# A change to a kernel

A Trainium2 kernel in Tile. Each change is traced through the code before it is run; then its result is given, and at the end why.

## The kernel

This version passes the check below. Parts that the changes do not touch are left out, as marked.

~~~python
from contextlib import ExitStack
import concourse.bass as bass
import concourse.tile as tile
from concourse import mybir
from concourse.bass import ts
from concourse.masks import make_identity
from concourse._compat import with_exitstack
F32 = mybir.dt.float32
BF16 = mybir.dt.bfloat16
F16 = mybir.dt.float16
I32 = mybir.dt.int32
AF = mybir.ActivationFunctionType
ALU = mybir.AluOpType
AX = mybir.AxisListType
PSUM = bass.MemoryType.PSUM
DRAM = bass.MemoryType.DRAM
SP = mybir.EngineType.SP
LN_EPS = 1e-5
DEN_EPS = 1e-8
FLT_MAX = 3.4028234663852886e38
@with_exitstack
def rwkv_moe_block(
# ... lines 23 to 42 left out
):
    nc = tc.nc
    P = 128
    B, T, C = x.shape
    E, _, H = w1.shape
    K = 2
    NC = C // P
    NH = H // P
    TB = 512
    NS = TB // P
    NTOK = B * T
    NB = NTOK // TB
    BPS = T // TB
    NT = NTOK // P
    NU = K * NT + E - 1
    NPAIR = K * NT // 2
    NSING = NU - 2 * NPAIR
    NRARE = 2
    NW = NPAIR + NSING
    NFULL = -((E * (2 * P - 1) - K * NTOK) // (2 * P))
    ROW = C + 2 * E
    HT = NT // 2
    EW = 32
    x_rows = x.rearrange("b t d -> (b t) d")
    x_t = x.rearrange("b (n p) d -> p (b n) d", p=P)
    out_rows = out.rearrange("b t d -> (b t) d")
    out_t = out.rearrange("b (n p) d -> p (b n) d", p=P)
    const = ctx.enter_context(tc.tile_pool(name="const", bufs=1))
    dram = ctx.enter_context(tc.tile_pool(name="dram", bufs=1, space=DRAM))
    small = ctx.enter_context(tc.tile_pool(name="small", bufs=2))
    w1_own = ctx.enter_context(tc.tile_pool(name="w1_own", bufs=1))
    kvr_pool = ctx.enter_context(tc.tile_pool(name="kvr", bufs=NB // 2))
    ps_h = ctx.enter_context(tc.tile_pool(name="ps_h", bufs=2, space=PSUM))
    ps_y = ctx.enter_context(tc.tile_pool(name="ps_y", bufs=2, space=PSUM))
    ps_a = ctx.enter_context(tc.tile_pool(name="ps_a", bufs=2, space=PSUM))
    ps_t = ctx.enter_context(tc.tile_pool(name="ps_t", bufs=2, space=PSUM))
    table = dram.tile([NTOK, ROW], F32, name="table")
    acc = dram.tile([NTOK + 2 * P, C], F32, name="acc")
    rare = dram.tile([NTOK + 2 * P, C], F32, name="rare")
    table_t = table.rearrange("(n p) r -> p n r", p=P)
    rare_t = rare[0:NTOK, :].rearrange("(n p) d -> p n d", p=P)
    acc_t = acc[0:NTOK, :].rearrange("(n p) d -> p n d", p=P)
    projecting = ctx.enter_context(ExitStack())
    mixes = projecting.enter_context(tc.tile_pool(name="mixes", bufs=6))
    routing = ctx.enter_context(ExitStack())
    xa_pool = routing.enter_context(tc.tile_pool(name="xa", bufs=1))
    rout = routing.enter_context(tc.tile_pool(name="rout", bufs=1))
    fronts = routing.enter_context(ExitStack())
    rpool = fronts.enter_context(tc.tile_pool(name="rpool", bufs=2, side="right"))
    order = ctx.enter_context(tc.manual_schedule())
    xts = []
    def load_x(b):
        t = rpool.tile([P, NS, C], F32, tag="x", bufs=NB - 1, name=f"x_{b}")
        if b:
            nc.sync.dma_start(t, x_t[:, ts(b, NS), :])
        else:
            for i in range(NS):
                (nc.sync, nc.scalar)[i % 2].dma_start(t[:, i, :], x_t[:, i, :])
        xts.append(t)
    load_x(0)
    br_bc = const.tile([P, E], F32, name="br_bc")
    nc.vector.memset(br_bc, 0.0)
    NV = 6
    rows = rpool.tile([NV * NC, P], F32, bufs=1, name="rows")
    b1_rows = rpool.tile([E * NH, P], F32, bufs=1, name="b1_rows")
# ... lines 108 to 117 left out
    def load_w():
        nm, src = next(sources)
        t = const.tile([P, NC, C], F32, name=nm)
        nc.sync.dma_start(t, src.rearrange("(c p) o -> p c o", p=P))
        attn_w.append(t)
# ... lines 123 to 126 left out
    early = rpool.tile([P, 1], F32, bufs=1, name="early")
# ... lines 128 to 132 left out
    wr_sb = const.tile([P, NC, EW], F32, name="wr_sb")
# ... lines 134 to 140 left out
    ident = const.tile([P, P], F32, name="ident")
    make_identity(nc, ident)
    idle = rpool.tile([P, TB], BF16, bufs=1, name="idle")
    nc.vector.memset(idle, 0.0)
    xaTs = [None] * NB
    xaTs[0] = xa_pool.tile([P, NC, TB + 1], F32, name="xaT_0")
    nc.gpsimd.memset(xaTs[0][:, :, 0:1], 0.0)
    power = rout.tile([P, HT], F32, name="power")
    nc.vector.memset(power, -0.5)
    place = rout.tile([P, 2], F32, name="place")
    nc.gpsimd.iota(
        place, [[NPAIR, 2]], base=0, channel_multiplier=1, allow_small_or_imprecise_dtypes=True
    )
    CH = 8
    def ramp(nm, n):
        t = rout.tile([P, n, 2], F16, name=nm)
        nc.gpsimd.iota(
            t, [[1, n], [0, 2]], base=0, channel_multiplier=0,
            allow_small_or_imprecise_dtypes=True,
        )
        return t
    lo_iota, hi_iota = ramp("lo_iota", P), ramp("hi_iota", NU)
    at_pair = rout.tile([P, 1], F32, name="at_pair")
    at_unit = place[:, 1:2]
    wlim = rout.tile([P, 2 * E], F32, name="wlim")
    nc.vector.memset(wlim, 1.0)
    nc.vector.memset(wlim[:, E - 1 : E], float(1 - E))
    offs = rout.tile([P, 2], F32, name="offs")
    nc.vector.memset(offs, 0.0)
    held = rout.tile([P, 2, 2 * E], F32, name="held")
    nc.vector.memset(held, 0.0)
    prio = rout.tile([P, NT, E], F32, name="prio")
    for e in range(E):
        nc.vector.memset(prio[:, :, e : e + 1], float(E - e))
    den_eps = const.tile([P, 1], F32, name="den_eps")
    nc.vector.memset(den_eps, DEN_EPS)
    ones = const.tile([P, P], BF16, name="ones")
    nc.vector.memset(ones, 1.0)
    restart = rout.tile([P, E, NT], F32, name="restart")
    nc.vector.memset(restart, 1.0)
    nc.vector.memset(restart[:, :, 0:1], 0.0)
    restart3 = rout.tile([P, 3, E], F32, name="restart3")
    nc.vector.memset(restart3, 1.0)
    nc.vector.memset(restart3[:, :, 0:1], 0.0)
    rr_all = rout.tile([P, NT], F32, name="rr_all")
    ve_all = rout.tile([P, NT], F32, name="ve_all")
    sd2 = const.tile([P, NT], F32, name="sd2")
    sps = [ps_y.tile([P, HT, EW], F32, tag="py", name=f"sp{h}") for h in range(2)]
    rrs, mrrs = [None] * NB, [None] * NB
    def mk(nm, shape):
        return rpool.tile(shape, F32, bufs=1, name=nm)
    NORMED = (0, 1, 4, 5, 6, 7)
    def stats(b):
        st, mv = mk(f"st_{b}", [P, NS, 6]), mk(f"mv_{b}", [P, NS, 2])
        mean, var = mv[:, :, 0], mv[:, :, 1]
        at = ts(b, NS)
        rrs[b] = rr_all[:, at]
        w, mrr = mk(f"w_{b}", [P, NS]), None
        for half in ((0, 1), (2, 3)) if b == 0 else (range(NS),):
            for i in half:
                nc.vector.bn_stats(st[:, i, :], xts[b][:, i, :])
            for i in half:
                nc.vector.bn_aggr(mv[:, i, :], st[:, i, :])
            g = slice(half[0], half[-1] + 1)
            nc.gpsimd.tensor_scalar(
                w[:, g], var[:, g], 1.0 + LN_EPS, LN_EPS * LN_EPS, ALU.mult, ALU.add
            )
            nc.gpsimd.tensor_tensor(rrs[b][:, g], w[:, g], power[:, g], ALU.pow)
        if b not in NORMED:
            less_mean, mrr = mk(f"less_mean_{b}", [P, NS]), mk(f"mrr_{b}", [P, NS])
            nc.gpsimd.tensor_scalar(less_mean, mean, -1.0, 0.0, ALU.mult, ALU.add)
            nc.gpsimd.tensor_tensor(mrr, less_mean, rrs[b], ALU.mult)
        nc.gpsimd.tensor_scalar(ve_all[:, at], var, LN_EPS, 0.0, ALU.add, ALU.add)
        mrrs[b] = (mean, mrr)
    def divisors(half):
        at = slice(half * HT, (half + 1) * HT)
        nc.gpsimd.tensor_tensor(rs[:, at], ve_all[:, at], power, ALU.pow)
    def undivided():
        inv_rr = rt("inv_rr", (P, NT))
        nc.vector.reciprocal(inv_rr, rr_all)
        nc.vector.tensor_tensor(sd2, rs, inv_rr, ALU.mult)
    x2s = [None] * NB
    def normed(b):
        xt = xts[b]
        mean, mrr = mrrs[b]
        x2 = x2s[b] = rpool.tile([P, NS, C], F32, tag="x2", bufs=3, name=f"x2_{b}")
        for t in range(NS):
            r = rrs[b][:, t : t + 1]
            if t or b in NORMED:
                nc.vector.tensor_scalar(
                    x2[:, t, :], xt[:, t, :], mean[:, t : t + 1], r, ALU.subtract, ALU.mult
                )
            else:
                nc.scalar.activation(
                    x2[:, t, :], xt[:, t, :], AF.Identity, bias=mrr[:, t : t + 1], scale=r
                )
        nc.sync.dma_start(table_t[:, ts(b, NS), 0:C], x2)
    def follow(b):
        if b > 0 and b % BPS:
            nc.gpsimd.tensor_copy(xaTs[b][:, :, 0:1], xaTs[b - 1][:, :, TB : TB + 1])
        elif b > 0:
            nc.gpsimd.memset(xaTs[b][:, :, 0:1], 0.0)
    x2Ts = [None] * NB
    def turned(b):
        x2 = x2s[b]
        x2T = x2Ts[b] = rpool.tile([P, NC, TB], F32, tag="x2T", name=f"x2T_{b}")
        if b:
            xaTs[b] = xa_pool.tile([P, NC, TB + 1], F32, name=f"xaT_{b}")
        xaT = xaTs[b]
        tps = []
        if b == 0:
            m = mixes.tile([P, NC, TB], F32, tag="mix", name="mix0_0")
            nc.vector.tensor_tensor(m[:, :, 0], vecs(5), vecs(1), ALU.mult)
            blends[0].append(m)
        for c in range(NC):
            tp = ps_t.tile([P, TB], F32, tag="pt", name=f"tp_{b}_{c}")
# ... lines 257 to 281 left out
    def turned_on():
        for c in range(NC):
            nc.vector.tensor_copy(x2Ts[0][:, c, :], first_tps[c])
    blends = [[] for _ in range(NB)]
    s8s = [None] * NB
    def scored(b):
        p8 = ps_a.tile([P, P], F32, tag="pa", name=f"p8_{b}")
        for c in range(NC):
            for t in range(NS):
                nc.tensor.matmul(
                    p8[t * EW : (t + 1) * EW, :], wr_sb[:, c, :], x2Ts[b][:, c, ts(t, P)],
                    start=(c == 0), stop=(c == NC - 1), skip_group_check=True,
                    tile_position=(0, t * EW),
                )
        s8s[b] = rpool.tile([P, P], F32, tag="s8", name=f"s8_{b}")
        nc.scalar.copy(s8s[b], p8)
    def routed(b):
        i = b * NS % HT
        sp = sps[b * NS // HT][:, i : i + NS, :]
        nc.tensor.transpose(sp.rearrange("p t e -> p (t e)"), s8s[b], ident)
    BY_DX = (1, 2)
    ahead = []
    def parts(b, i):
        m = mixes.tile([P, NC, TB], F32, tag="mix", name=f"mix{i}_{b}")
        for c in range(NC):
            nc.scalar.activation(
                m[:, c, :], xaTs[b][:, c, 0:TB], AF.Copy, scale=unmixed[:, i, c : c + 1]
            )
            if c == NC - 1:
                ahead.append(m)
            yield
    def weighted(b, i):
        for _ in parts(b, i):
            pass
    def preparer():
        for b in range(max(BY_DX) + 1, NB):
            for i in range(3):
                yield from parts(b, i)
    preparing = preparer()
    def blender():
        for b in range(NB):
            now, last = xaTs[b][:, :, 1 : TB + 1], xaTs[b][:, :, 0:TB]
            if b in BY_DX:
                dx = rpool.tile([P, NC, TB], F32, tag="dx", bufs=1, name=f"dx_{b}")
                nc.vector.tensor_tensor(dx, now, last, ALU.subtract)
            for i in range(3) if b else (1, 2):
                if b in BY_DX:
                    m = mixes.tile([P, NC, TB], F32, tag="mix", name=f"mix{i}_{b}")
# ... lines 330 to 343 left out
    def mix(n):
        for _ in range(n):
            next(blending)
    kvr = [None] * NB
    NFIRST, WITHOUT = 9, (16, 17)
    def pieces():
        done = 0
        for b in range(NB):
            pool = kvr_pool if b < NB // 2 else kvr_late
            kvr[b] = pool.tile([P, 3, NC, TB], F32, tag="kvr", name=f"kvr_{b}")
            for i, (w, f, sign) in enumerate(
                ((wk_sb, AF.Exp, 1.0), (wv_sb, AF.Copy, 1.0), (wrr_sb, AF.Exp, -1.0))
            ):
                for o in range(NC):
                    m = blends[b][i]
                    p = ps_a.tile([P, TB], F32, tag="pa", name=f"p{i}_{b}_{o}")
# ... lines 360 to 369 left out
    def some(n):
        for _ in range(n):
            next(projected)
    def rt(nm, shape=(P, NT, E), dtype=F32, tag=None):
        return rout.tile(list(shape), dtype, tag=tag or nm, name=nm)
# ... lines 375 to 379 left out
    def bt(ap, n=NT):
        return ap.unsqueeze(2).to_broadcast([P, n, E])
    def be(ap):
        return ap.unsqueeze(2).to_broadcast([P, E, NT])
    def first_best(s, m, h):
        nc.vector.tensor_reduce(m, s, AX.X, ALU.max)
        nc.vector.tensor_tensor(cand, s, bt(m), ALU.is_equal)
        nc.vector.tensor_tensor(cand, cand, prio, ALU.mult)
        nc.vector.tensor_reduce(top, cand, AX.X, ALU.max)
        nc.vector.tensor_tensor(h, cand, bt(top), ALU.is_equal)
# ... lines 390 to 407 left out
    warm = ps_h.tile([P, TB], F32, tag="ph", name="warm")
    def keep_warm(n):
        for _ in range(n):
            nc.tensor.matmul(warm, idle[:, 0:P], idle, start=True, stop=True)
# ... lines 412 to 414 left out
    colp = ps_t.tile([P, NV * NC], F32, tag="pt", name="colp")
    nc.tensor.transpose(colp, rows, ident[: NV * NC, : NV * NC])
    cols = const.tile([P, NV * NC], F32, name="cols")
    nc.scalar.copy(cols, colp)
    b1_cols = const.tile([P, E * NH], F32, name="b1_cols")
    b1cols = dram.tile([E, P, NH], F32, name="b1cols")
    def vecs(i):
        return cols[:, i * NC : (i + 1) * NC]
    def vec(i, c):
        return cols[:, i * NC + c : i * NC + c + 1]
    td = const.tile([P, NC], F32, name="td")
    unmixed = const.tile([P, 3, NC], F32, name="unmixed")
# ... lines 427 to 429 left out
    first_by = const.tile([P, 2, NC], F32, name="first_by")
# ... lines 431 to 434 left out
    upper = const.tile([P, P], BF16, name="upper")
    nc.gpsimd.memset(upper, 1.0)
    nc.gpsimd.affine_select(
        out=upper, in_=upper, compare_op=ALU.is_gt, fill=0.0, base=0,
        pattern=[[1, P]], channel_multiplier=-1,
    )
    e_iota = rout.tile([P, E], F32, name="e_iota")
    nc.gpsimd.iota(
        e_iota, [[1, E]], base=0, channel_multiplier=0, allow_small_or_imprecise_dtypes=True
    )
    token = rout.tile([P, NT], F16, name="token")
    for i in range(2):
        nc.gpsimd.iota(
            token[:, i * HT : (i + 1) * HT], [[P, HT]], base=(-NTOK // 2, 1)[i],
            channel_multiplier=1, allow_small_or_imprecise_dtypes=True,
        )
    rest_row = rout.tile([P, NU], F32, name="rest_row")
    nc.gpsimd.iota(
        rest_row[:, 0 : NU - 1].rearrange("p (a b) -> p a b", b=2), [[0, NU // 2], [P, 2]],
        base=NTOK, channel_multiplier=1, allow_small_or_imprecise_dtypes=True,
    )
    nc.gpsimd.iota(
        rest_row[:, NU - 1 : NU], [[0, 1]], base=NTOK, channel_multiplier=1,
        allow_small_or_imprecise_dtypes=True,
    )
    less = rout.tile([P, NU], F32, name="less")
    nc.gpsimd.tensor_scalar(less, rest_row, float(-NTOK // 2), 0.0, ALU.add, ALU.add)
    zero = rpool.tile([P, C], F32, bufs=1, name="zero")
    nc.gpsimd.memset(zero, 0.0)
# ... lines 464 to 495 left out
    for i in range(2):
        nc.sync.dma_start(acc[NTOK + i * P : NTOK + (i + 1) * P, :], zero)
    some(1)
    normed(4)
# ... lines 500 to 537 left out
    b1p = ps_t.tile([P, E * NH], F32, tag="pt", name="b1p")
# ... lines 539 to 549 left out
    kvr_late = ctx.enter_context(tc.tile_pool(name="kvr_late", bufs=NB // 2, side="right"))
    some(6)
    pre = ps_t.tile([P, 2, E * NT], F32, tag="pt", name="pre")
# ... lines 553 to 567 left out
    )
    ni = rt("ni", (P, 3, E), I32)
    nc.vector.tensor_copy(ni[:, 0, :], cum[:, :, NT - 1])
    rank = rt("rank", (P, E, NT))
    rank_flat = rank.rearrange("p e t -> p (e t)")
    nc.vector.tensor_tensor(rank_flat, cum_flat, pre[:, 1, :], ALU.subtract)
    nc.vector.tensor_scalar(ni[:, 1, :], ni[:, 0, :], 8, None, ALU.logical_shift_right)
    nc.vector.tensor_scalar(ni[:, 2, :], ni[:, 0, :], 2 * P - 1, None, ALU.bitwise_and)
    nc.vector.tensor_tensor(rank_flat, rank_flat, pre[:, 0, :], ALU.add)
    fhs = rt("fhs", (P, 3, E))
    rem = rt("rem", (P, E))
    nc.vector.tensor_copy(fhs[:, 0, :], ni[:, 1, :])
    nc.vector.tensor_copy(rem, ni[:, 2, :])
    g1 = rt("g1", (P, NT))
    nc.vector.reciprocal(g1, tot)
    nc.vector.tensor_scalar(fhs[:, 1, :], rem, float(P + 1), None, ALU.is_ge)
    nc.vector.scalar_tensor_tensor(
        fhs[:, 2, :], rem, 1.0, fhs[:, 1, :], ALU.is_ge, ALU.subtract
    )
    fcum = rt("fcum", (P, 3, E))
    nc.vector.tensor_tensor_scan(
        fcum.rearrange("p a e -> p (a e)"), restart3.rearrange("p a e -> p (a e)"),
        fhs.rearrange("p a e -> p (a e)"), 0.0, ALU.mult, ALU.add,
    )
    fbef = rt("fbef", (P, 3, E))
    nc.vector.tensor_tensor(fbef, fcum, fhs, ALU.subtract)
    full = fcum[:, 0, E - 1 : E]
    base_h = rt("base_h", (P, E))
    nc.vector.tensor_scalar(base_h, fbef[:, 1, :], full, float(2 * P), ALU.add, ALU.mult)
    pairs = rt("pairs", (P, 1))
    nc.vector.tensor_tensor(pairs, full, fcum[:, 1, E - 1 : E], ALU.add)
    pairs_p = rt("pairs_p", (P, 1))
    nc.vector.tensor_scalar(pairs_p, pairs, float(P), None, ALU.mult)
    at_s = rt("at_s", (P, E))
    nc.vector.tensor_scalar(at_s, fbef[:, 2, :], pairs, float(P), ALU.add, ALU.mult)
    base_s = rt("base_s", (P, E))
    nc.vector.tensor_scalar(base_s, at_s, float(NPAIR * P), pairs_p, ALU.min, ALU.max)
    nc.vector.tensor_tensor(base_s, base_s, at_s, ALU.add)
    base_f = rt("base_f", (P, E))
    nc.vector.tensor_scalar(base_f, fbef[:, 0, :], float(2 * P), None, ALU.mult)
    thr = rt("thr", (P, E))
    nc.vector.tensor_scalar(thr, fhs[:, 0, :], float(2 * P), None, ALU.mult)
    nc.vector.tensor_tensor(base_h, base_h, base_s, ALU.subtract)
    nc.vector.tensor_tensor(base_h, base_h, fhs[:, 1, :], ALU.mult)
    nc.vector.tensor_tensor(base_h, base_h, base_s, ALU.add)
    delta = rt("delta", (P, E))
    nc.vector.scalar_tensor_tensor(
        delta, fcum[:, 0, :], float(-2 * P), base_h, ALU.mult, ALU.add
    )
    some(1)
    pos = rt("pos", (P, E, NT), tag="cand")
    nc.vector.tensor_tensor(pos, rank, be(thr), ALU.is_ge)
    nc.vector.tensor_tensor(pos, pos, be(delta), ALU.mult)
    nc.vector.tensor_tensor(pos, pos, rank, ALU.add)
    nc.vector.tensor_tensor(pos, pos, be(base_f), ALU.add)
    mix(2)
    some(1)
# ... lines 625 to 631 left out
    nc.gpsimd.tensor_copy(rw[:, :, E : 2 * E], bt(sd2))
    nc.sync.dma_start(table_t[:, :, C:ROW], rw)
    posk = rt("posk", (P, K, NT))
    for k, h in enumerate((hot1, hot2)):
        at = rt(f"at{k}", tag=("score", "rest")[k])
        nc.vector.tensor_tensor(at, pos.rearrange("p e t -> p t e"), h, ALU.mult)
        nc.vector.tensor_reduce(posk[:, k, :], at, AX.X, ALU.add)
    posi = rt("posi", (P, K * NT), I32)
    nc.vector.tensor_copy(posi, posk.rearrange("p k t -> p (k t)"))
    half = rt("half", (P, 2, K * NT), I32)
    nc.vector.tensor_scalar(half[:, 0, :], posi, P - 1, None, ALU.bitwise_and)
    nc.vector.tensor_scalar(half[:, 1, :], posi, 7, None, ALU.logical_shift_right)
    lohi = rt("lohi", (P, 2, K * NT), F16)
    nc.vector.tensor_copy(lohi, half)
# ... lines 646 to 648 left out
    whose_i = const.tile([P, NW], I32, name="whose_i")
    rarely = const.tile([P, 1], I32, name="rarely")
    mine = const.tile([P, NW, E], F32, name="mine")
    whose = ps_t.tile([P, NW], F32, tag="pt", name="whose")
    def experts_of_places():
        nc.vector.tensor_scalar(
            at_pair, place[:, 0:1], 0.5, float(NPAIR // 2), ALU.mult, ALU.add
        )
        nc.vector.tensor_copy(offs[:, 1:2], full)
        nc.vector.tensor_tensor(at_pair, at_pair, place[:, 0:1], ALU.min)
        lim = rt("lim", (P, 2, E))
        nc.vector.tensor_tensor(
            lim, fcum[:, 0:2, :], offs.unsqueeze(2).to_broadcast([P, 2, E]), ALU.add
        )
        nc.vector.scalar_tensor_tensor(
            held[:, 0, :], lim.rearrange("p a e -> p (a e)"), at_pair, wlim,
            ALU.is_le, ALU.mult,
        )
        before_s = rt("before_s", (P, 1))
        nc.vector.tensor_scalar(before_s, pairs, float(NPAIR), pairs, ALU.max, ALU.add)
        nth = rt("nth", (P, 1))
        nc.vector.tensor_tensor(nth, at_unit, before_s, ALU.subtract)
        nc.vector.tensor_scalar(held[:, 1, 0:E], fcum[:, 2, :], nth, None, ALU.is_le)
        by = rt("by", (P, 2))
        nc.vector.tensor_reduce(by, held, AX.X, ALU.add)
        paired = rt("paired", (P, 1))
        nc.vector.tensor_scalar(paired, nth, 0.0, None, ALU.is_lt)
        expert = rt("expert", (P, 1))
        nc.vector.tensor_scalar(
            expert, by[:, 0:1], by[:, 1:2], paired, ALU.subtract, ALU.mult
        )
        nc.vector.tensor_scalar(expert, expert, by[:, 1:2], float(E - 1), ALU.add, ALU.min)
        on_row = rt("on_row", (P, NW), BF16)
        nc.vector.tensor_scalar(on_row, ident[:, 0:NW], expert, None, ALU.mult)
        nc.tensor.matmul(whose, ones, on_row, start=True, stop=True)
        nc.vector.tensor_copy(whose_i, whose)
    def experts_later():
        last = rt("last", (P, 2))
        nc.vector.tensor_scalar(last[:, 0:1], fcum[:, 2, E - 1 : E], pairs, None, ALU.add)
        nc.vector.tensor_scalar(
            last[:, 1:2], last[:, 0:1], float(NPAIR), pairs, ALU.min, ALU.max
        )
        nc.vector.tensor_scalar(
            last[:, 0:1], last[:, 0:1], last[:, 1:2], float(NRARE - NU), ALU.add, ALU.add
        )
        nc.vector.tensor_scalar_max(rarely, last[:, 0:1], 0.0)
        nc.vector.tensor_tensor(
            mine, whose.unsqueeze(2).to_broadcast([P, NW, E]),
            e_iota.unsqueeze(1).to_broadcast([P, NW, E]), ALU.is_equal,
        )
    inv = ps_y.tile([P, NU], F32, tag="py", name="inv")
    opool = routing.enter_context(tc.tile_pool(name="opool", bufs=3))
    MIX, SOME = (0, 1, 0, 1, 0, 1, 0, 1), (1, 1, 1, 1, 1, 1, 1, 1)
    for i0 in range(0, K * NT, CH):
        tables = []
        for nm, n, src, ramp2 in (("a", P, lo, lo_iota), ("b", NU, hi, hi_iota)):
            t = opool.tile([P, CH // 2, n, 2], F16, tag=f"oh_{nm}", name=f"oh_{nm}_{i0}")
# ... lines 706 to 714 left out
        bt_ = opool.tile([P, CH // 2, NU, 2], F16, tag="oh_t", name=f"oh_t_{i0}")
# ... lines 716 to 734 left out
    into = const.tile([P, NU], I32, name="into")
    nc.vector.scalar_tensor_tensor(into, row, float(NTOK // 2), empty, ALU.add, ALU.add)
    frm = const.tile([P, NU], I32, name="frm")
# ... lines 738 to 747 left out
    gpool = ctx.enter_context(tc.tile_pool(name="gpool", bufs=4, side="right"))
    wpool = ctx.enter_context(tc.tile_pool(name="wpool", bufs=2, side="right"))
    before, carry = {}, {}
    def scans(b, o):
        first = b % BPS == 0
        ek, v = kvr[b][:, 0, o, :], kvr[b][:, 1, o, :]
        decay = td[:, o : o + 1].to_broadcast([P, TB])
        last = [0.0, 0.0] if first else carry[o]
        d = a1.tile([P, TB], F32, tag=f"den{o}", name=f"den_{b}_{o}")
        n = a1.tile([P, TB], F32, tag=f"num{o}", name=f"num_{b}_{o}")
        nc.vector.tensor_tensor_scan(d, decay, ek, last[0], ALU.mult, ALU.add)
        kv = a1.tile([P, TB], F32, tag="kv", name=f"kv_{b}_{o}")
        nc.vector.tensor_tensor(kv, ek, v, ALU.mult)
        nc.vector.tensor_tensor_scan(n, decay, kv, last[1], ALU.mult, ALU.add)
        before[o] = (d, n)
        if (b + 1) % BPS:
            carry[o] = []
            for i, t in enumerate((d, n)):
                c = small.tile([P, 1], F32, tag=f"last{o}{i}", name=f"last{i}_{b}_{o}")
                nc.vector.tensor_copy(c, t[:, TB - 1 : TB])
                carry[o].append(c)
    NLATE = 4
    zs = {}
    def gated(b, o):
        if o == 0:
            late = b - (NB - NLATE)
            if late < 0:
                zs[b] = a1.tile([P, NC, TB], F32, tag="z", name=f"z_{b}")
            else:
                if late % 2 == 0:
                    zs["late"] = kvr_pool.tile(
                        [P, 2, NC, TB], F32, tag="kvr", name=f"z_late{late // 2}"
                    )
                zs[b] = zs["late"][:, late % 2]
        d, n = before[o]
        er = kvr[b][:, 2, o, :]
        dn = a1.tile([P, TB], F32, tag="dn", name=f"dn_{b}_{o}")
        nc.scalar.activation(dn, d, AF.Identity, bias=den_eps)
        nc.vector.scalar_tensor_tensor(dn, er, 1.0, dn, ALU.add, ALU.mult)
        nc.vector.reciprocal(dn, dn)
        z = zs[b][:, o, :]
        if b >= NB - NLATE:
            z, n, dn = (
                z.rearrange("p (n m) -> p m n", n=NS),
                *(a.rearrange("p (m n) -> p m n", n=NS) for a in (n, dn)),
            )
        nc.vector.tensor_tensor(z, n, dn, ALU.mult)
    def attended(b):
        z = zs[b]
        o_sb = a1.tile([P, NS, C], F32, tag="o_sb", name=f"o_sb_{b}")
        for t in range(NS):
            op = ps_a.tile([P, C], F32, tag="pa", name=f"op_{b}_{t}")
            for c in range(NC):
                nc.tensor.matmul(
                    op, z[:, c, ts(t, P)], wo_sb[:, c, :], start=(c == 0), stop=(c == NC - 1)
                )
            nc.scalar.copy(o_sb[:, t, :], op)
        return o_sb
    seq = []
    for i in range(NPAIR - NFULL):
        seq.append(NPAIR - 1 - i)
        if i < NSING - NRARE:
            seq.append(NPAIR + i)
    SW = len(seq)
    seq += list(range(NFULL - 1, -1, -1))
    NSTEP = len(seq)
    seq += list(range(NW - NRARE, NW))
    assert len(seq) == NW
    def units(w):
        return [2 * w, 2 * w + 1] if w < NPAIR else [NPAIR + w]
    weights, rows_of, xTs, gates = {}, {}, {}, {}
    def expert_of(s):
        w = seq[s]
        return nc.values_load(
            whose_i[0:1, w : w + 1], engines=[SP], min_val=0, max_val=E - 1,
            skip_runtime_bounds_check_because="held to the experts by a minimum above",
        )
    def load_first(s):
        ev = expert_of(s)
        pool = wpool if s % 3 else w1_own
        b1_sb = pool.tile([P, NH], F32, tag="b1", name=f"b1_{s}")
        nc.sync.dma_start(b1_sb, b1cols[bass.ds(ev, 1)].rearrange("a p h -> p (a h)"))
        w1_sb = pool.tile([P, NC, H], F32, tag="w1", name=f"w1_{s}")
        nc.sync.dma_start(w1_sb, w1[bass.ds(ev, 1)].rearrange("a (c p) h -> p (a c) h", p=P))
        weights[s, 1] = (w1_sb, b1_sb)
    def load_second(s):
        ev = expert_of(s)
        b2_sb = wpool.tile([P, C], F32, tag="b2", name=f"b2_{s}")
        nc.sync.dma_start(b2_sb, b2[bass.ds(ev, 1), :].to_broadcast([P, C]))
        w2_sb = wpool.tile([P, NH, C], F32, tag="w2", name=f"w2_{s}")
        nc.sync.dma_start(w2_sb, w2[bass.ds(ev, 1)].rearrange("a (c p) d -> p (a c) d", p=P))
        weights[s, 2] = (w2_sb, b2_sb)
    def gather(s):
        rows_of[s] = []
        for i, u in enumerate(units(seq[s])):
            g = gpool.tile([P, ROW], F32, tag=f"xg{i}", name=f"xg_{s}_{i}")
            nc.gpsimd.indirect_dma_start(
                out=g, out_offset=None, in_=table,
                in_offset=bass.IndirectOffsetOnAxis(ap=frm[:, u : u + 1], axis=0),
                bounds_check=NTOK - 1,
            )
            rows_of[s].append(g)
    def unnorm(s):
        for g in rows_of[s]:
            nc.vector.tensor_scalar(
                g[:, 0:C], g[:, 0:C], g[:, C + E : C + E + 1], None, ALU.mult
            )
    def gate(s):
        gates[s] = []
        for i, g in enumerate(rows_of[s]):
            gm = small.tile([P, E], F32, tag=f"gm{i}", name=f"gm_{s}_{i}")
            nc.vector.tensor_tensor(gm, g[:, C : C + E], mine[:, seq[s], :], ALU.mult)
            g1_ = small.tile([P, 1], F32, tag=f"gate{i}", bufs=3, name=f"gate_{s}_{i}")
            nc.vector.tensor_reduce(g1_, gm, AX.X, ALU.add)
            gates[s].append(g1_)
    def turn(s):
        n = len(rows_of[s]) * P
        xp = ps_t.tile([P, NC, n], F32, tag="pt", name=f"xp_{s}")
        for i, g in enumerate(rows_of[s]):
            for c in range(NC):
                nc.tensor.transpose(xp[:, c, ts(i, P)], g[:, ts(c, P)], ident)
        xT = xTs[s] = gpool.tile([P, NC, n], F32, tag="xT", bufs=2, name=f"xT_{s}")
        nc.vector.tensor_copy(xT, xp)
    def first_product(s):
        w1_sb, b1_sb = weights[s, 1]
        xT = xTs[s]
        n = xT.shape[2]
        hs = []
        for j in range(NH):
            hp = ps_h.tile([P, n], F32, tag="ph", name=f"hp_{s}_{j}")
            for c in range(NC):
                nc.tensor.matmul(
                    hp, w1_sb[:, c, ts(j, P)], xT[:, c, :], start=(c == 0), stop=(c == NC - 1)
                )
            h = hpool.tile([P, 2 * P], F32, tag="h", name=f"h_{s}_{j}")
            nc.scalar.activation(h[:, 0:n], hp, AF.Relu, bias=b1_sb[:, j : j + 1])
            hs.append(h)
        return hs
    def second_product(s, hs, i):
        w2_sb, b2_sb = weights[s, 2]
        u = units(seq[s])[i]
        yp = ps_y.tile([P, C], F32, tag="py", name=f"yp_{s}_{i}")
        for j in range(NH):
            nc.tensor.matmul(
                yp, hs[j][:, ts(i, P)], w2_sb[:, j, :], start=(j == 0), stop=(j == NH - 1)
            )
        y = ypool.tile([P, C], F32, tag="y", name=f"y_{s}_{i}")
        if s == NSTEP - 1:
            nc.vector.scalar_tensor_tensor(y, yp, gates[s][i], b2g[i], ALU.mult, ALU.add)
        else:
            nc.vector.tensor_tensor(y, yp, b2_sb, ALU.add)
            nc.vector.tensor_scalar(y, y, gates[s][i], None, ALU.mult)
        to, last = (out_rows, NTOK - 1)
        if not SW <= s < NSTEP:
            to, last = (acc if s < SW else rare), NTOK + 2 * P - 1
        return nc.gpsimd.indirect_dma_start(
            out=to, out_offset=bass.IndirectOffsetOnAxis(ap=into[:, u : u + 1], axis=0),
            in_=y, in_offset=None, bounds_check=last, compute_op=ALU.add,
        )
    gather(0)
# ... lines 908 to 920 left out
    a1 = ctx.enter_context(tc.tile_pool(name="a1", bufs=1))
    hpool = ctx.enter_context(tc.tile_pool(name="hpool", bufs=2 * NH))
    ypool = ctx.enter_context(tc.tile_pool(name="ypool", bufs=5))
    turns = 0
    b2g = []
    for s in range(NSTEP):
        if s != SW:
            if s + 1 < NSTEP:
                load_second(s + 1)
            if s + 2 < NSTEP:
                load_first(s + 2)
        if s + 3 < NSTEP:
            gather(s + 3)
        hs = first_product(s)
        b = NB
        if len(units(seq[s])) == 2:
            b, o = divmod(turns, NC)
            turns += 1
            if o == 0 and 1 <= b <= NB - NLATE:
                o_sb = attended(b - 1)
                to = (acc_t if s < SW else out_t)[:, ts(b - 1, NS), :]
                nc.gpsimd.dma_start(to, o_sb, accum_op=ALU.add)
        if b < NB:
            scans(b, o)
        if s + 1 < NSTEP:
            turn(s + 1)
        if b < NB:
            gated(b, o)
        if s == NSTEP - 1:
            for i in range(len(units(seq[s]))):
                t = a1.tile([P, C], F32, tag=f"b2g{i}", name=f"b2g_{i}")
                nc.vector.tensor_scalar(t, weights[s, 2][1], gates[s][i], None, ALU.mult)
                b2g.append(t)
        adds = [second_product(s, hs, i) for i in range(len(units(seq[s])))]
        if len(adds) == 2:
            tc.declare_no_dep(
                adds[1].ins, adds[0].ins.name,
                reason="a pair's two units hold different tokens",
            )
        if s + 2 < NSTEP:
            unnorm(s + 2)
            gate(s + 2)
        if s == SW - 1:
            load_second(s + 2)
            load_first(s + 3)
            nc.sync.dma_start(out_rows, acc[0:NTOK, :])
    late = [(b, t) for b in range(NB - NLATE, NB) for t in range(0, NS, 2)]
    out_l = {
        b: out_rows[b * TB : (b + 1) * TB, :].rearrange("(p n) d -> p n d", p=P)
        for b in range(NB - NLATE, NB)
    }
    sums = {}
    for b, t in late:
        if t == 0 and b % 2 == 0:
            two = kvr_pool.tile([P, 2, NS, C], F32, tag="kvr", name=f"sums_{b}")
            sums[b], sums[b + 1] = two[:, 0], two[:, 1]
        nc.sync.dma_start(sums[b][:, t : t + 2, :], out_l[b][:, t : t + 2, :])
    for i, (b, t) in enumerate(late):
        pool, tag = ((ps_a, "pa"), (ps_t, "pt"), (ps_h, "ph"), (ps_y, "py"))[i // 2]
        op = pool.tile([P, 2, C], F32, tag=tag, name=f"op_{b}_{t}")
# ... lines 981 to 987 left out
        nc.vector.tensor_tensor(done, op, done, ALU.add)
        if b == NB - 1:
            (nc.scalar, nc.sync)[i % 2].dma_start(out_l[b][:, t : t + 2, :], done)
        elif t:
            nc.scalar.dma_start(out_l[b], sums[b])
    taken = nc.values_load(
        rarely[0:1, 0:1], min_val=0, max_val=NRARE,
        skip_runtime_bounds_check_because="counted above",
    )
    with tc.If(taken > 0):
        nil = a1.tile([P, NS, C], F32, tag="o_sb", name="nil")
        nc.vector.memset(nil, 0.0)
        for b in range(NB):
            nc.sync.dma_start(rare_t[:, ts(b, NS), :], nil)
        nc.sync.dma_start(rare[NTOK : NTOK + P, :], nil[:, 0, :])
        nc.sync.dma_start(rare[NTOK + P : NTOK + 2 * P, :], nil[:, 0, :])
        for s in range(NSTEP, NW):
            load_first(s)
            load_second(s)
# ... lines 1007 to 1011 left out
        for b in range(NB):
            more = a1.tile([P, NS, C], F32, tag="o_sb", name=f"more_{b}")
            nc.sync.dma_start(more, rare_t[:, ts(b, NS), :])
            nc.gpsimd.dma_start(out_t[:, ts(b, NS), :], more, accum_op=ALU.add)
_P = "L0_attn_"
_F = "L0_ffn_"
_INS = [
# ... lines 1019 to 1022 left out
_TRANSPOSED = {_P + "Wk", _P + "Wv", _P + "Wr", _P + "Wo"}
def kernel(**inputs):
# ... lines 1025 to 1031 left out
    for name in _INS:
# ... lines 1033 to 1035 left out
        args.append(
            nc.dram_tensor(
# ... lines 1038 to 1041 left out
    o = nc.dram_tensor("out_0_dram", shape, _mybir.dt.float32, kind="ExternalOutput").ap()
# ... lines 1043 to 1047 left out
~~~

## The check

Each version is built for the chip and then run in the instruction-level simulator with its race detector on. The run must end, and the outputs must be finite and agree with the reference within bounds. A version can fail by a data race, a semaphore race, a deadlock, NaN or inf, wrong values, a read of memory that it has not written, or a refusal by the build. The simulator fills memory that was never written with NaN and refuses most reads of bytes that still belong to an earlier tile. Tile gives a tile its slot at its first write; tiles of one tag take their slots in the order in which the code first writes them, while other ready work may be reordered; a deadlock over slots is found when the kernel is built. The race detector takes semaphore waits and drains, with what follows from them, as order. Queue order serves between TensorE's matmuls and transposes, except in the row-tile case below; on another engine it does not order a compute instruction's write after an earlier compute instruction's read, whatever the distance. It also counts as data races, when nothing orders them, two engines on one PSUM bank and 32-partition quadrant, reads included; two matmuls from different row tiles of one tiling mode into one bank and quadrant; and two Pool instructions in which different Q7 cores both read or both write the same 16 partitions, the cores being counted from each operand's start partition. A wait on an engine's compute instruction covers its earlier compute instructions. Most reads of SBUF or PSUM bytes last written under another tensor's name are refused, padding included.

## Change 1, to the kernel above

~~~diff
--- before.py
+++ after.py
@@ -54,12 +54,13 @@
     NB = NTOK // TB
     BPS = T // TB
     NT = NTOK // P
-    NU = K * NT + E - 1
-    NPAIR = K * NT // 2
-    NSING = NU - 2 * NPAIR
-    NRARE = 2
-    NW = NPAIR + NSING
-    NFULL = -((E * (2 * P - 1) - K * NTOK) // (2 * P))
+    NTRI, NPAIR, NRARE = 5, 27, 5
+    U0 = 3 * NTRI
+    NU = U0 + 2 * NPAIR + NRARE
+    W3 = NPAIR + NRARE
+    NW = W3 + NTRI
+    NFULL = -((3 * P * NTRI + (E - 1) * (2 * P - 1) - K * NTOK) // (2 * P))
+    assert (E, NT) == (8, 32)
     ROW = C + 2 * E
     HT = NT // 2
     EW = 32
@@ -77,8 +78,8 @@
     ps_a = ctx.enter_context(tc.tile_pool(name="ps_a", bufs=2, space=PSUM))
     ps_t = ctx.enter_context(tc.tile_pool(name="ps_t", bufs=2, space=PSUM))
     table = dram.tile([NTOK, ROW], F32, name="table")
-    acc = dram.tile([NTOK + 2 * P, C], F32, name="acc")
-    rare = dram.tile([NTOK + 2 * P, C], F32, name="rare")
+    acc = dram.tile([NTOK + 3 * P, C], F32, name="acc")
+    rare = dram.tile([NTOK + P, C], F32, name="rare")
     table_t = table.rearrange("(n p) r -> p n r", p=P)
     rare_t = rare[0:NTOK, :].rearrange("(n p) d -> p n d", p=P)
     acc_t = acc[0:NTOK, :].rearrange("(n p) d -> p n d", p=P)
@@ -167,7 +168,7 @@
     nc.vector.memset(wlim[:, E - 1 : E], float(1 - E))
     offs = rout.tile([P, 2], F32, name="offs")
     nc.vector.memset(offs, 0.0)
-    held = rout.tile([P, 2, 2 * E], F32, name="held")
+    held = rout.tile([P, 3, 2 * E], F32, name="held")
     nc.vector.memset(held, 0.0)
     prio = rout.tile([P, NT, E], F32, name="prio")
     for e in range(E):
@@ -179,9 +180,9 @@
     restart = rout.tile([P, E, NT], F32, name="restart")
     nc.vector.memset(restart, 1.0)
     nc.vector.memset(restart[:, :, 0:1], 0.0)
-    restart3 = rout.tile([P, 3, E], F32, name="restart3")
-    nc.vector.memset(restart3, 1.0)
-    nc.vector.memset(restart3[:, :, 0:1], 0.0)
+    restart4 = rout.tile([P, 4, E], F32, name="restart4")
+    nc.vector.memset(restart4, 1.0)
+    nc.vector.memset(restart4[:, :, 0:1], 0.0)
     rr_all = rout.tile([P, NT], F32, name="rr_all")
     ve_all = rout.tile([P, NT], F32, name="ve_all")
     sd2 = const.tile([P, NT], F32, name="sd2")
@@ -449,14 +450,14 @@
             channel_multiplier=1, allow_small_or_imprecise_dtypes=True,
         )
     rest_row = rout.tile([P, NU], F32, name="rest_row")
-    nc.gpsimd.iota(
-        rest_row[:, 0 : NU - 1].rearrange("p (a b) -> p a b", b=2), [[0, NU // 2], [P, 2]],
-        base=NTOK, channel_multiplier=1, allow_small_or_imprecise_dtypes=True,
-    )
-    nc.gpsimd.iota(
-        rest_row[:, NU - 1 : NU], [[0, 1]], base=NTOK, channel_multiplier=1,
-        allow_small_or_imprecise_dtypes=True,
-    )
+    at = 0
+    for n, size in ((NTRI, 3), (NPAIR, 2), (NRARE, 1)):
+        nc.gpsimd.iota(
+            rest_row[:, at : at + n * size].rearrange("p (a b) -> p a b", b=size),
+            [[0, n], [P, size]],
+            base=NTOK, channel_multiplier=1, allow_small_or_imprecise_dtypes=True,
+        )
+        at += n * size
     less = rout.tile([P, NU], F32, name="less")
     nc.gpsimd.tensor_scalar(less, rest_row, float(-NTOK // 2), 0.0, ALU.add, ALU.add)
     zero = rpool.tile([P, C], F32, bufs=1, name="zero")
@@ -493,7 +494,7 @@
     follow(3)
     some(1)
     stats(5)
-    for i in range(2):
+    for i in range(3):
         nc.sync.dma_start(acc[NTOK + i * P : NTOK + (i + 1) * P, :], zero)
     some(1)
     normed(4)
@@ -574,46 +575,82 @@
     nc.vector.tensor_scalar(ni[:, 1, :], ni[:, 0, :], 8, None, ALU.logical_shift_right)
     nc.vector.tensor_scalar(ni[:, 2, :], ni[:, 0, :], 2 * P - 1, None, ALU.bitwise_and)
     nc.vector.tensor_tensor(rank_flat, rank_flat, pre[:, 0, :], ALU.add)
-    fhs = rt("fhs", (P, 3, E))
-    rem = rt("rem", (P, E))
-    nc.vector.tensor_copy(fhs[:, 0, :], ni[:, 1, :])
+    vv, rem = rt("vv", (P, E)), rt("rem", (P, E))
     nc.vector.tensor_copy(rem, ni[:, 2, :])
+    nc.vector.tensor_copy(vv, ni[:, 1, :])
+    fhs = rt("fhs", (P, 4, E))
+    over, odd = rt("over", (P, E)), rt("odd", (P, E))
+    nc.vector.tensor_scalar(over, rem, float(P + 1), None, ALU.is_ge)
     g1 = rt("g1", (P, NT))
+    nc.vector.scalar_tensor_tensor(odd, rem, 1.0, over, ALU.is_ge, ALU.subtract)
     nc.vector.reciprocal(g1, tot)
-    nc.vector.tensor_scalar(fhs[:, 1, :], rem, float(P + 1), None, ALU.is_ge)
-    nc.vector.scalar_tensor_tensor(
-        fhs[:, 2, :], rem, 1.0, fhs[:, 1, :], ALU.is_ge, ALU.subtract
-    )
-    fcum = rt("fcum", (P, 3, E))
+    wish, upto = rt("wish", (P, E)), rt("upto", (P, E))
+    nc.vector.scalar_tensor_tensor(wish, vv, 1.0, odd, ALU.is_ge, ALU.mult)
+    pr = rt("pr", (P, E))
+    nc.vector.tensor_tensor(pr, vv, over, ALU.add)
+    nc.vector.tensor_tensor_scan(upto, restart4[:, 0, :], wish, 0.0, ALU.mult, ALU.add)
+    own, left = rt("own", (P, E)), rt("left", (P, 1))
+    nc.vector.scalar_tensor_tensor(own, upto, float(NTRI), wish, ALU.is_le, ALU.mult)
+    nc.vector.tensor_scalar(
+        left, upto[:, E - 1 : E], -1.0, float(NTRI + 2), ALU.mult, ALU.add
+    )
+    nc.vector.tensor_tensor(pr, pr, own, ALU.subtract)
+    nc.vector.tensor_scalar_max(left, left, 2.0)
+    three = rt("three", (P, E))
+    nc.vector.tensor_scalar(three, pr, 3.0, None, ALU.is_ge)
+    nc.vector.tensor_tensor(fhs[:, 2, :], odd, own, ALU.subtract)
+    nc.vector.tensor_tensor_scan(upto, restart4[:, 0, :], three, 0.0, ALU.mult, ALU.add)
+    more = rt("more", (P, E))
+    nc.vector.tensor_scalar(more, upto, -2.0, left, ALU.mult, ALU.add)
+    nc.vector.tensor_scalar(more, more, 0.0, 2.0, ALU.max, ALU.min)
+    nc.vector.tensor_tensor(more, more, three, ALU.mult)
+    for_more = rt("for_more", (P, E))
+    nc.vector.tensor_tensor(fhs[:, 1, :], more, over, ALU.is_lt)
+    nc.vector.scalar_tensor_tensor(for_more, more, 2.0, more, ALU.is_ge, ALU.add)
+    nc.vector.tensor_tensor(fhs[:, 3, :], own, more, ALU.add)
+    nc.vector.tensor_tensor(pr, pr, fhs[:, 1, :], ALU.subtract)
+    nc.vector.tensor_tensor(fhs[:, 0, :], pr, for_more, ALU.subtract)
+    fcum = rt("fcum", (P, 4, E))
     nc.vector.tensor_tensor_scan(
-        fcum.rearrange("p a e -> p (a e)"), restart3.rearrange("p a e -> p (a e)"),
+        fcum.rearrange("p a e -> p (a e)"), restart4.rearrange("p a e -> p (a e)"),
         fhs.rearrange("p a e -> p (a e)"), 0.0, ALU.mult, ALU.add,
     )
-    fbef = rt("fbef", (P, 3, E))
+    thr = rt("thr", (P, E))
+    nc.vector.tensor_scalar(thr, fhs[:, 0, :], float(2 * P), None, ALU.mult)
+    fbef = rt("fbef", (P, 4, E))
     nc.vector.tensor_tensor(fbef, fcum, fhs, ALU.subtract)
     full = fcum[:, 0, E - 1 : E]
-    base_h = rt("base_h", (P, E))
-    nc.vector.tensor_scalar(base_h, fbef[:, 1, :], full, float(2 * P), ALU.add, ALU.mult)
     pairs = rt("pairs", (P, 1))
     nc.vector.tensor_tensor(pairs, full, fcum[:, 1, E - 1 : E], ALU.add)
+    base_t = rt("base_t", (P, E))
+    nc.vector.tensor_scalar(
+        base_t, fbef[:, 3, :], float(3 * P), float(-U0 * P), ALU.mult, ALU.add
+    )
+    base_h = rt("base_h", (P, E))
+    nc.vector.scalar_tensor_tensor(
+        base_h, fbef[:, 1, :], full, fhs[:, 1, :], ALU.add, ALU.mult
+    )
     pairs_p = rt("pairs_p", (P, 1))
     nc.vector.tensor_scalar(pairs_p, pairs, float(P), None, ALU.mult)
     at_s = rt("at_s", (P, E))
     nc.vector.tensor_scalar(at_s, fbef[:, 2, :], pairs, float(P), ALU.add, ALU.mult)
+    nc.vector.scalar_tensor_tensor(base_t, fhs[:, 3, :], 1.0, base_t, ALU.is_ge, ALU.mult)
     base_s = rt("base_s", (P, E))
     nc.vector.tensor_scalar(base_s, at_s, float(NPAIR * P), pairs_p, ALU.min, ALU.max)
+    nc.vector.scalar_tensor_tensor(
+        base_t, base_h, float(2 * P), base_t, ALU.mult, ALU.add
+    )
     nc.vector.tensor_tensor(base_s, base_s, at_s, ALU.add)
     base_f = rt("base_f", (P, E))
-    nc.vector.tensor_scalar(base_f, fbef[:, 0, :], float(2 * P), None, ALU.mult)
-    thr = rt("thr", (P, E))
-    nc.vector.tensor_scalar(thr, fhs[:, 0, :], float(2 * P), None, ALU.mult)
-    nc.vector.tensor_tensor(base_h, base_h, base_s, ALU.subtract)
-    nc.vector.tensor_tensor(base_h, base_h, fhs[:, 1, :], ALU.mult)
-    nc.vector.tensor_tensor(base_h, base_h, base_s, ALU.add)
+    nc.vector.tensor_scalar(
+        base_f, fbef[:, 0, :], float(2 * P), float(U0 * P), ALU.mult, ALU.add
+    )
+    nc.vector.tensor_tensor(base_s, base_s, fhs[:, 2, :], ALU.mult)
     delta = rt("delta", (P, E))
     nc.vector.scalar_tensor_tensor(
-        delta, fcum[:, 0, :], float(-2 * P), base_h, ALU.mult, ALU.add
-    )
+        delta, fcum[:, 0, :], float(-2 * P), base_t, ALU.mult, ALU.add
+    )
+    nc.vector.tensor_tensor(delta, delta, base_s, ALU.add)
     some(1)
     pos = rt("pos", (P, E, NT), tag="cand")
     nc.vector.tensor_tensor(pos, rank, be(thr), ALU.is_ge)
@@ -652,7 +689,7 @@
     whose = ps_t.tile([P, NW], F32, tag="pt", name="whose")
     def experts_of_places():
         nc.vector.tensor_scalar(
-            at_pair, place[:, 0:1], 0.5, float(NPAIR // 2), ALU.mult, ALU.add
+            at_pair, place[:, 0:1], 0.5, NPAIR / 2, ALU.mult, ALU.add
         )
         nc.vector.tensor_copy(offs[:, 1:2], full)
         nc.vector.tensor_tensor(at_pair, at_pair, place[:, 0:1], ALU.min)
@@ -669,7 +706,10 @@
         nth = rt("nth", (P, 1))
         nc.vector.tensor_tensor(nth, at_unit, before_s, ALU.subtract)
         nc.vector.tensor_scalar(held[:, 1, 0:E], fcum[:, 2, :], nth, None, ALU.is_le)
-        by = rt("by", (P, 2))
+        nc.vector.tensor_scalar(
+            held[:, 2, 0:E], fcum[:, 3, :], place[:, 0:1], None, ALU.is_le
+        )
+        by = rt("by", (P, 3))
         nc.vector.tensor_reduce(by, held, AX.X, ALU.add)
         paired = rt("paired", (P, 1))
         nc.vector.tensor_scalar(paired, nth, 0.0, None, ALU.is_lt)
@@ -679,7 +719,10 @@
         )
         nc.vector.tensor_scalar(expert, expert, by[:, 1:2], float(E - 1), ALU.add, ALU.min)
         on_row = rt("on_row", (P, NW), BF16)
-        nc.vector.tensor_scalar(on_row, ident[:, 0:NW], expert, None, ALU.mult)
+        nc.vector.tensor_scalar(
+            on_row[:, W3:NW], ident[:, 0:NTRI], by[:, 2:3], float(E - 1), ALU.mult, ALU.min
+        )
+        nc.vector.tensor_scalar(on_row[:, 0:W3], ident[:, 0:W3], expert, None, ALU.mult)
         nc.tensor.matmul(whose, ones, on_row, start=True, stop=True)
         nc.vector.tensor_copy(whose_i, whose)
     def experts_later():
@@ -689,7 +732,7 @@
             last[:, 1:2], last[:, 0:1], float(NPAIR), pairs, ALU.min, ALU.max
         )
         nc.vector.tensor_scalar(
-            last[:, 0:1], last[:, 0:1], last[:, 1:2], float(NRARE - NU), ALU.add, ALU.add
+            last[:, 0:1], last[:, 0:1], last[:, 1:2], float(-2 * NPAIR), ALU.add, ALU.add
         )
         nc.vector.tensor_scalar_max(rarely, last[:, 0:1], 0.0)
         nc.vector.tensor_tensor(
@@ -806,15 +849,17 @@
     seq = []
     for i in range(NPAIR - NFULL):
         seq.append(NPAIR - 1 - i)
-        if i < NSING - NRARE:
-            seq.append(NPAIR + i)
+        if i < NTRI:
+            seq.append(W3 + i)
     SW = len(seq)
     seq += list(range(NFULL - 1, -1, -1))
     NSTEP = len(seq)
-    seq += list(range(NW - NRARE, NW))
+    seq += list(range(NPAIR, W3))
     assert len(seq) == NW
     def units(w):
-        return [2 * w, 2 * w + 1] if w < NPAIR else [NPAIR + w]
+        if w >= W3:
+            return [3 * (w - W3) + i for i in range(3)]
+        return [U0 + 2 * w, U0 + 2 * w + 1] if w < NPAIR else [U0 + NPAIR + w]
     weights, rows_of, xTs, gates = {}, {}, {}, {}
     def expert_of(s):
         w = seq[s]
@@ -840,7 +885,9 @@
     def gather(s):
         rows_of[s] = []
         for i, u in enumerate(units(seq[s])):
-            g = gpool.tile([P, ROW], F32, tag=f"xg{i}", name=f"xg_{s}_{i}")
+            g = gpool.tile(
+                [P, ROW], F32, tag=f"xg{i}", bufs=4 if i < 2 else 2, name=f"xg_{s}_{i}"
+            )
             nc.gpsimd.indirect_dma_start(
                 out=g, out_offset=None, in_=table,
                 in_offset=bass.IndirectOffsetOnAxis(ap=frm[:, u : u + 1], axis=0),
@@ -862,12 +909,14 @@
             gates[s].append(g1_)
     def turn(s):
         n = len(rows_of[s]) * P
-        xp = ps_t.tile([P, NC, n], F32, tag="pt", name=f"xp_{s}")
-        for i, g in enumerate(rows_of[s]):
-            for c in range(NC):
-                nc.tensor.transpose(xp[:, c, ts(i, P)], g[:, ts(c, P)], ident)
         xT = xTs[s] = gpool.tile([P, NC, n], F32, tag="xT", bufs=2, name=f"xT_{s}")
-        nc.vector.tensor_copy(xT, xp)
+        chunks = [range(NC)] if n <= 2 * P else [[c] for c in range(NC)]
+        for cs in chunks:
+            xp = ps_t.tile([P, len(cs), n], F32, tag="pt", name=f"xp_{s}_{cs[0]}")
+            for i, g in enumerate(rows_of[s]):
+                for c in cs:
+                    nc.tensor.transpose(xp[:, c - cs[0], ts(i, P)], g[:, ts(c, P)], ident)
+            nc.vector.tensor_copy(xT[:, cs[0] : cs[-1] + 1, :], xp)
     def first_product(s):
         w1_sb, b1_sb = weights[s, 1]
         xT = xTs[s]
@@ -879,7 +928,7 @@
                 nc.tensor.matmul(
                     hp, w1_sb[:, c, ts(j, P)], xT[:, c, :], start=(c == 0), stop=(c == NC - 1)
                 )
-            h = hpool.tile([P, 2 * P], F32, tag="h", name=f"h_{s}_{j}")
+            h = hpool.tile([P, 3 * P], F32, tag="h", name=f"h_{s}_{j}")
             nc.scalar.activation(h[:, 0:n], hp, AF.Relu, bias=b1_sb[:, j : j + 1])
             hs.append(h)
         return hs
@@ -892,14 +941,13 @@
                 yp, hs[j][:, ts(i, P)], w2_sb[:, j, :], start=(j == 0), stop=(j == NH - 1)
             )
         y = ypool.tile([P, C], F32, tag="y", name=f"y_{s}_{i}")
-        if s == NSTEP - 1:
-            nc.vector.scalar_tensor_tensor(y, yp, gates[s][i], b2g[i], ALU.mult, ALU.add)
-        else:
-            nc.vector.tensor_tensor(y, yp, b2_sb, ALU.add)
-            nc.vector.tensor_scalar(y, y, gates[s][i], None, ALU.mult)
-        to, last = (out_rows, NTOK - 1)
-        if not SW <= s < NSTEP:
-            to, last = (acc if s < SW else rare), NTOK + 2 * P - 1
+        nc.vector.tensor_tensor(y, yp, b2_sb, ALU.add)
+        nc.vector.tensor_scalar(y, y, gates[s][i], None, ALU.mult)
+        to, last = out_rows, NTOK - 1
+        if s < SW:
+            to, last = acc, NTOK + 3 * P - 1
+        elif s >= NSTEP:
+            to, last = rare, NTOK + P - 1
         return nc.gpsimd.indirect_dma_start(
             out=to, out_offset=bass.IndirectOffsetOnAxis(ap=into[:, u : u + 1], axis=0),
             in_=y, in_offset=None, bounds_check=last, compute_op=ALU.add,
@@ -919,10 +967,8 @@
     gate(1)
     projecting.close()
     a1 = ctx.enter_context(tc.tile_pool(name="a1", bufs=1))
-    hpool = ctx.enter_context(tc.tile_pool(name="hpool", bufs=2 * NH))
+    hpool = ctx.enter_context(tc.tile_pool(name="hpool", bufs=NH + 2))
     ypool = ctx.enter_context(tc.tile_pool(name="ypool", bufs=5))
-    turns = 0
-    b2g = []
     for s in range(NSTEP):
         if s != SW:
             if s + 1 < NSTEP:
@@ -932,31 +978,24 @@
         if s + 3 < NSTEP:
             gather(s + 3)
         hs = first_product(s)
-        b = NB
-        if len(units(seq[s])) == 2:
-            b, o = divmod(turns, NC)
-            turns += 1
-            if o == 0 and 1 <= b <= NB - NLATE:
-                o_sb = attended(b - 1)
-                to = (acc_t if s < SW else out_t)[:, ts(b - 1, NS), :]
-                nc.gpsimd.dma_start(to, o_sb, accum_op=ALU.add)
+        b, o = divmod(s, NC)
+        if o == 0 and 1 <= b <= NB - NLATE:
+            o_sb = attended(b - 1)
+            to = (acc_t if s < SW else out_t)[:, ts(b - 1, NS), :]
+            nc.gpsimd.dma_start(to, o_sb, accum_op=ALU.add)
         if b < NB:
             scans(b, o)
         if s + 1 < NSTEP:
             turn(s + 1)
         if b < NB:
             gated(b, o)
-        if s == NSTEP - 1:
-            for i in range(len(units(seq[s]))):
-                t = a1.tile([P, C], F32, tag=f"b2g{i}", name=f"b2g_{i}")
-                nc.vector.tensor_scalar(t, weights[s, 2][1], gates[s][i], None, ALU.mult)
-                b2g.append(t)
         adds = [second_product(s, hs, i) for i in range(len(units(seq[s])))]
-        if len(adds) == 2:
-            tc.declare_no_dep(
-                adds[1].ins, adds[0].ins.name,
-                reason="a pair's two units hold different tokens",
-            )
+        for i in range(len(adds)):
+            for k in range(i):
+                tc.declare_no_dep(
+                    adds[i].ins, adds[k].ins.name,
+                    reason="a step's units hold different tokens",
+                )
         if s + 2 < NSTEP:
             unnorm(s + 2)
             gate(s + 2)
@@ -1000,7 +1039,6 @@
         for b in range(NB):
             nc.sync.dma_start(rare_t[:, ts(b, NS), :], nil)
         nc.sync.dma_start(rare[NTOK : NTOK + P, :], nil[:, 0, :])
-        nc.sync.dma_start(rare[NTOK + P : NTOK + 2 * P, :], nil[:, 0, :])
         for s in range(NSTEP, NW):
             load_first(s)
             load_second(s)
~~~

### Trace

1. Hunks in diff order.
 - Constants: `NTRI, NPAIR, NRARE = 5, 27, 5`, `U0`, `NU`, `W3`, `NW`, `NFULL`.
 - DRAM `acc` grows by 128 rows, `rare` shrinks by 128.
 - `held` goes to 3 rows, `restart3` becomes `restart4`, `rest_row` is filled in a loop, and `acc` gets a third padding write.
 - The placing arithmetic is rewritten: `vv`, `own`, `more`, `fhs` with 4 rows, `base_t`.
 - `experts_of_places` and `experts_later` change; `on_row` is filled in two slices.
 - `seq` and `units` change; tag `xg2` has 2 slots.
 - `turn` splits over two `pt` tiles; `h` is 384 wide; `b2g` goes; `hpool` has NH+2 slots.
 - Attention runs on every step, `declare_no_dep` covers all pairs of adds, and one rare zeroing goes.

2. Constants. `assert (E, NT) == (8, 32)` gives NTOK = 4096 and NB = 8. U0 = 15, NU = 15+54+5 = 74, W3 = 32, NW = 37. NFULL = -((1920+1785-8192)//256) = -(-4487//256) = 18. `seq` takes 9 pairs (26..18) with 32..36 between, so SW = 14; then 17..0 gives NSTEP = 32; then 27..31 gives 37 = NW. Units: triples 0..14, pairs 15..68, and w=27 gives 15+27+27 = 69, up to 73. No gap and no overlap.

3. `rest_row`. Slices 0:15, 15:69, 69:74 cover all 74 columns. The largest value is 4096+256+127 = 4479, and `acc` has 4480 rows with bound `NTOK + 3 * P - 1` = 4479. All three padding blocks are zeroed before any add. Singles use only 4096..4223, and `rare` has 4224 rows, whose last block is still zeroed. But can two-unit content reach rare places? Those places use the single-type rows, one unit per step, so the bound still holds.

4. Placing, by cases. For rem 1..128 with vv≥1, `own`=1 and `pr`=vv-1: the tail is 256+rem ≤ 384, one triple. `more`=2 takes `for_more`=3 pairs: the tail is at most 768, or 512+rem ≤ 767 with `over`. `more`=1 takes one pair into 384 places. `own`=1 with `more`=2 leaves at most 1152 = 3·384. Can `fhs` rows 1, 2 and 3 be set together for one expert? Row 1 needs `more < over`, so `more`=0 and odd=0. Row 2 is odd without own: vv=0 means `three`=0, while a wish past the fifth means `left` was raised to 2 and `upto*-2+2` ≤ 0 for every three. Exclusive.

5. `pos`. For rank ≥ thr the sum is rank - 2P·fhs0 + U0·P + base_t + base_s. A triple has base_t = 384·fbef3 - U0·P, so U0 cancels. A half pair adds 256·(fbef1+full) on top of U0·P. A single adds the clamped `base_s`, masked by `fhs[:, 2, :]`. The order `base_t` mask, then `base_h` added, is right because `base_h` is already masked by fhs1. Everything is below 9472, exact in fp32, and the high part ≤ 73 is exact in F16.

6. Are steps 14..31 always full? Tails hold at most 5·384 + 7·255 = 3705, leaving 4487 tokens, hence at least 18 full pairs. No empty place reaches `out_rows`, whose bound is NTOK-1.

7. Do five rare places suffice? Pairs plus singles start at most at 39. Five wishes remove 10. W=0 with three eligible experts removes 7. With only two eligible and W=0, waste is at most 6·255+2·127 = 1784 < 1792, so the start is 38 and 6 go, giving 32. W=1 removes 2+6 given two eligible; one eligible cannot occur, since an expert holds at most 4096 and 6·512+896 = 3968 < 4096. W=2 with one removes 4+3, W=3 removes 6+3, W=4 removes 8+1. So at most 32 = 27+5. When pairs alone pass 27, each costs two rare units: all-over rests give at most 35-6 = 29 pairs, four units. The mixed cases were not all enumerated; such inputs would be unusual.

8. Experts. `NPAIR / 2` = 13.5: place 27 compares 27, place 28 compares 27.5, and an integer `fcum` ≤ 27.5 acts as the floor, matching units 54 and 55 of pair 27. `held[:, 2, 0:E]` is written and the rest of row 2 comes from the memset, so `by[:, 2:3]` counts the experts whose triples end at or before the place. `on_row[:, W3:NW]` applies min 7 to ident·by: off-diagonal zeros stay 0. Both slices precede the matmul. `last` gives pairs+S-27, matching step 7; `max_val=NRARE` is 5.

9. Shapes and PSUM. C=256 follows from `xp` [P, NC, 256] F32 filling at most one bank with `NC` = 2. The new `xp` [P,1,384] is 1536 bytes, `hp` is 1536 bytes; the Trainium skill's PSUM page limits an output to one 2 KiB bank, 512 fp32. `pt` has 2 slots, and each `xp` is copied out before the next turn needs its slot. Transposes write distinct columns, each `pt` tile in its own bank.

10. Slots. Triples fall at s = 1,3,5,7,9. `xg2` holds 1 and 3; `gather(5)` comes at step 2 and `turn(1)` ran at step 0. `xg0` holds 0..3, and `gather(4)` at step 1 follows `turn(0)`. `h`: NH live until `second_product(s)` ends, which precedes `first_product(s+1)` on PE, and the Activation work in between needs none of those slots. `y`: 3+2 = 5 slots. At s=13 `load_second(15)` follows the last use of weights 13; `load_first(16)` goes to `wpool`, also freed by 13. No cycle.

11. Attention. `divmod(s, 2)`: b=0 at s=0, `attended(0..3)` at s=2,4,6,8, all before SW, so all go to `acc` before the copy at s=13. `z` is rewritten in `gated(b,0)` after `attended(b-1)`. `z_late0` at s=8 and `z_late1` at s=12 follow the last reads of kvr_0 (s=1) and kvr_1 (s=3). b=7 ends at s=15.

12. Adds. A step's units belong to one expert, so their tokens differ; empties go to NTOK, NTOK+128, NTOK+256 blocks. The three DMAs left unordered touch disjoint rows. The warning of the Trainium skill's DMA page about accumulates on the same bytes is met within a step; other steps keep the tracked order.

13. SBUF at the step loop, in bytes, with H=1024 (NH=8) assumed because the shape is unprinted. const 12096, kvr twice 98304, w1_own 8224, wpool 34880, gpool 10880+6144 = 17024, small 736, a1 20480, hpool 10·1536 = 15360, ypool 5120. The sum is 212224. The Trainium skill gives about 208 KiB, leaving about 600. The older version sums to 210912 by the same count. Left-out const tiles would count in both; the fit is narrow. The routing phase grows by roughly 1 KiB and its total cannot be formed.

14. Operands. `left` is [P,1] and written before use. `restart4[:, 0, :]` starts with 0, a plain scan. `at`, `more` and `n` are rebound at the top level, but printed functions use their own. `b2g` has no printed reader left.

15. Weighing. No wrong index, unwritten read or slot cycle was found. What remains is the narrow space sum and unseen lines (best_two, blender, kernel, pieces, turned partly left out). The riskiest new access is the three unordered adds into `acc`, closed by `rest_row`'s `[P, size]` pattern and the one-expert-per-step placing. The forecast is a pass, with a build refusal for space as the main alternative.

Verdict before the run: it passes the check (chance of passing: 80 in 100).

### Result

The version passed the check. It also gave the right result on a Trainium2 chip.

## Why change 1 passed

A near version was refused by the build:

~~~text
ValueError: Not enough space for pool "hpool" with 18 kb per partition, max_allocated=0 in MemoryType.SB. There was 16.46875 kb per partition left
  Pool allocated at kernel.py:969
  line 1088, in kernel: rwkv_moe_block(tc, *args, o)
~~~

From that version to this one (the hunks that bear on the fault; 2 others are left out):

~~~diff
--- before.py
+++ after.py
@@ -886,5 +886,7 @@
         rows_of[s] = []
         for i, u in enumerate(units(seq[s])):
-            g = gpool.tile([P, ROW], F32, tag=f"xg{i}", name=f"xg_{s}_{i}")
+            g = gpool.tile(
+                [P, ROW], F32, tag=f"xg{i}", bufs=4 if i < 2 else 2, name=f"xg_{s}_{i}"
+            )
             nc.gpsimd.indirect_dma_start(
                 out=g, out_offset=None, in_=table,
@@ -940,12 +942,11 @@
             )
         y = ypool.tile([P, C], F32, tag="y", name=f"y_{s}_{i}")
-        if s == NSTEP - 1:
-            nc.vector.scalar_tensor_tensor(y, yp, gates[s][i], b2g[i], ALU.mult, ALU.add)
-        else:
-            nc.vector.tensor_tensor(y, yp, b2_sb, ALU.add)
-            nc.vector.tensor_scalar(y, y, gates[s][i], None, ALU.mult)
-        to, last = (out_rows, NTOK - 1)
-        if not SW <= s < NSTEP:
-            to, last = (acc if s < SW else rare), NTOK + 2 * P - 1
+        nc.vector.tensor_tensor(y, yp, b2_sb, ALU.add)
+        nc.vector.tensor_scalar(y, y, gates[s][i], None, ALU.mult)
+        to, last = out_rows, NTOK - 1
+        if s < SW:
+            to, last = acc, NTOK + 3 * P - 1
+        elif s >= NSTEP:
+            to, last = rare, NTOK + P - 1
         return nc.gpsimd.indirect_dma_start(
             out=to, out_offset=bass.IndirectOffsetOnAxis(ap=into[:, u : u + 1], axis=0),
@@ -967,7 +968,6 @@
     projecting.close()
     a1 = ctx.enter_context(tc.tile_pool(name="a1", bufs=1))
-    hpool = ctx.enter_context(tc.tile_pool(name="hpool", bufs=NH + 4))
+    hpool = ctx.enter_context(tc.tile_pool(name="hpool", bufs=NH + 2))
     ypool = ctx.enter_context(tc.tile_pool(name="ypool", bufs=5))
-    b2g = []
     for s in range(NSTEP):
         if s != SW:
@@ -990,9 +990,4 @@
         if b < NB:
             gated(b, o)
-        if s == NSTEP - 1:
-            for i in range(len(units(seq[s]))):
-                t = a1.tile([P, C], F32, tag=f"b2g{i}", name=f"b2g_{i}")
-                nc.vector.tensor_scalar(t, weights[s, 2][1], gates[s][i], None, ALU.mult)
-                b2g.append(t)
         adds = [second_product(s, hs, i) for i in range(len(units(seq[s])))]
         for i in range(len(adds)):
~~~

The change could most easily break on SBUF space at `hpool` and `ypool`. The message states the rule: a pool must fit in what is left per partition.

In the near version `bufs=NH + 4` asked for 18 KiB. With `[P, 3 * P]` F32 at 1536 bytes that is 12 slots, so NH = 8. It had 16.46875 KiB (16864 bytes) left.

Three differences cure this:
- `bufs=NH + 2` needs 10·1536 = 15360 bytes.
- `bufs=4 if i < 2 else 2` takes two slots off `xg2`. With C = 256 (inferred, not printed), ROW is 272, a slot is 1088 bytes and 2176 are freed.
- Dropping tags `b2g0` and `b2g1` from `a1`, with their reader, frees 2·1024 = 2048 bytes.

That leaves 21088 bytes before `hpool` and 5728 after it. `ypool` takes 5·1024 = 5120, so about 608 remain. The smaller `hpool` alone would have fitted itself but left 1504 bytes for `ypool` (computed, not run). The `rare` edits are in DRAM and free no SBUF.

Fewer slots still serve. `xg2` is used only by the triples at s = 1, 3, 5, 7, 9, and step 1's rows are turned before `gather(5)`. `second_product(s)` needs only NH `h` tiles and precedes `first_product(s+1)` in program order.

The trace in hindsight. Step 13 decided it, with step 10 for the slots. Step 13's sum recounts to 212224, leaving about 600 bytes; the message implies about 608. It assumed H = 1024, which the message's 18 KiB confirms through NH = 8, and it also assumed four attention weight tiles and C = 256. Step 10's "`gather(4)` at step 1 follows `turn(0)`" rests on left-out lines. Step 7 left mixed rare cases unenumerated; the pass shows only that the tested inputs come out right. The pass settles the doubt over space in the step loop and in the routing phase, and over the left-out lines on those inputs.

To carry over. When a change widens tiles or adds a tag in pools that are open together, sum slots times bytes for every pool opened up to the last one, since a saving of 2 to 3 KiB can decide the build.
